# A change to a kernel

A Trainium2 kernel in raw Bass. Each change is traced through the code before it is run; then its result is given, and at the end why.

## The inputs

From the reference program:

~~~python
kernel_name = 'mk_adaln_d1_jaxref_r8_f7d8bc'
~~~

The reference program's inputs, by name, type and shape:

~~~text
L0_attn_x: float32 [16, 512, 128]
L0_attn_Win: float32 [128, 256]
L0_attn_bin_: float32 [256]
L0_attn_Bp: float32 [256, 16]
L0_attn_Cp: float32 [16, 256]
L0_attn_Dp: float32 [256]
L0_attn_Wout: float32 [256, 128]
L0_attn_bout: float32 [128]
L0_ffn_Wr: float32 [128, 8]
L0_ffn_br: float32 [8]
L0_ffn_W1: float32 [8, 128, 512]
L0_ffn_b1: float32 [8, 512]
L0_ffn_g1: float32 [8, 512]
L0_ffn_be1: float32 [8, 512]
L0_ffn_W2: float32 [8, 512, 128]
L0_ffn_b2: float32 [8, 128]
L0_ffn_g2: float32 [8, 128]
L0_ffn_be2: float32 [8, 128]
L0_c: float32 [16, 128]
L0_wmod: float32 [128, 768]
~~~

## The kernel

This version passes the check below. Parts that the changes do not touch are left out, as marked.

~~~python
from contextlib import ExitStack
import concourse.bass as bass
from concourse import mybir
def adaln_ssm_moe_kernel(nc, x_in, win_in, bin_in, bp_in, cp_in, dp_in, wout_in, bout_in, wr_in, br_in,
                         w1_in, b1_in, g1_in, be1_in, w2_in, b2_in, g2_in, be2_in, c_in, wmod_in, out):
    F32, F32R, BF16 = mybir.dt.float32, mybir.dt.float32r, mybir.dt.bfloat16
    I32, U32 = mybir.dt.int32, mybir.dt.uint32
    ALU = mybir.AluOpType
    ACT = mybir.ActivationFunctionType
    AX = mybir.AxisListType.X
    B, L, D = x_in.shape
    P = 128
    J = L // P
    T = B * L
    NT = T // P
    DI, NS = bp_in.shape
    CI = DI // P
    E, _, F = w1_in.shape
    CF = F // P
# ... lines 20 to 26 left out
    ROW = D + 2
# ... lines 28 to 32 left out
    assert ROUND1 % 8 == 0 and GROUP_ENDS[-1] == B and max(ROUND1, ROUND2) <= P
    assert D == P and B % 8 == 0 and E * CF == 4 * J * TOPK
    x_v = x_in.rearrange("b l d -> (b l) d").rearrange("(n p) d -> p n d", p=P)
# ... lines 36 to 42 left out
    with ExitStack() as ctx:
        def sb(name, shape, dt=F32):
            return ctx.enter_context(nc.sbuf_tensor(name, shape, dt))
        def sem(name):
            return ctx.enter_context(nc.semaphore(name))
        bank = [ctx.enter_context(nc.psum_tensor(f"bank{n}", [P, 512], F32)) for n in range(8)]
        X = sb("X", [P, NT, D])
        W1hi = sb("W1hi", [P, E, F], F32R)
        W1lo = sb("W1lo", [P, E, F], F32R)
# ... lines 52 to 62 left out
        wmod = sb("wmod", [P, 6 * D])
# ... lines 64 to 75 left out
        c_sb = setup_rows[0]
        c_act = setup_rows[1]
        cT = sb("cT", [P, B])
        mod = sb("mod", [P, 5, B])
        mod_sign = sb("mod_sign", [P, B])
        mod_abs = sb("mod_abs", [P, B])
        ga_bout = sb("ga_bout", [P, B])
        gb_raw = sb("gb_raw", [B, D])
        gb_sign = setup_rows[2]
        gb_abs = setup_rows[3]
# ... lines 86 to 90 left out
        b2_rows = shifts_flat[0:2, 2 * E * D:3 * E * D].rearrange("p (e d) -> p e d", e=E)
        w2_sums = means[0:2, 0:E, :]
        b1hi = sb("b1hi", [E, F], F32R)
        b1_parts = sb("b1_parts", [P, E, F], F32R)
# ... lines 95 to 98 left out
        before = sb("before", [P, P], BF16)
# ... lines 100 to 108 left out
        padding = sb("padding", [P, ROW])
# ... lines 110 to 117 left out
        assert L == F
# ... lines 119 to 152 left out
        w1_raw = [shifts_flat[:, q * W1E * F:(q + 1) * W1E * F].rearrange("p (e f) -> p e f", e=W1E) for q in range(2)]
# ... lines 154 to 174 left out
        v0 = [wmod[:, n * D:(n + 1) * D] for n in range(2)]
# ... lines 176 to 179 left out
        vs = [wmod[:, (2 + n) * D:(3 + n) * D] for n in range(4)] + [sb(f"vs_{n}", [P, D])[:] for n in range(4, VS)]
# ... lines 181 to 183 left out
        COUNTS = slice(2 * J * E, 2 * J * E + E)
# ... lines 185 to 188 left out
        LAST = B - 1
        HALF = J // 2
# ... lines 191 to 193 left out
        assert all(tiles_for(b) + 8 <= (EARLY_TURN + b - 1) * 8 for b in range(EARLY))
        early01 = [t[:].rearrange("p c l -> p (c l)").rearrange("p (j k) -> p j k", j=J) for t in xi]
        early_gb = [t[:, :].rearrange("p (j d) -> p j d", j=J) for t in scan]
        second_gb = [t[:, :].bitcast(F32).rearrange("p (j d) -> p j d", j=J) for t in spare_gb]
        idle_rows = rows_ring[:].rearrange("p k j r -> p (k j r)")
        late01 = {11: early01[1],
                  12: idle_rows[:, 0:J * TOPK * D].rearrange("p (j k) -> p j k", j=J),
                  13: idle_rows[:, J * TOPK * D:2 * J * TOPK * D].rearrange("p (j k) -> p j k", j=J),
                  14: mixT_both[:].rearrange("p q l -> p (q l)").rearrange("p (j k) -> p j k", j=J),
                  15: W2[:].rearrange("p e d -> p (e d)")[:, 0:J * TOPK * D].rearrange("p (j k) -> p j k", j=J)}
        late_gb = {11: second_gb[0], 12: second_gb[1], 13: early_gb[1], 14: second_gb[0], 15: early_gb[0]}
        late_total = {b: bank[b % 4][:].rearrange("p (j d) -> p j d", j=J) for b in range(EARLY, LAST)}
        assert EARLY == 11 and LAST == 15 and GROUP_ENDS[-2] == LAST
# ... lines 207 to 213 stand in the diff
        shifts_loaded = [sem(f"shifts_loaded{n}") for n in range(SLOTS)]
        b2_loaded = sem("b2_loaded")
        w1hi_ready, w1lo_ready = sem("w1hi_ready"), sem("w1lo_ready")
        spare_stored = sem("spare_stored")
        pool_consts = sem("pool_consts")
        dve_setup, act_setup, pe_setup = sem("dve_setup"), sem("act_setup"), sem("pe_setup")
        gb_stored, gb_loaded, b1_stored = sem("gb_stored"), sem("gb_loaded"), sem("b1_stored")
        (n1_ready, t1_done, h1T_ready, xi0_done, xi1_done, xi0_ready, xi1_ready, z_done,
         scan_ready, mix_ready, mix_done) = [sem(n) for n in (
             "n1_ready", "t1_done", "h1T_ready", "xi0_done", "xi1_done", "xi0_ready", "xi1_ready", "z_done",
             "scan_ready", "mix_ready", "mix_done")]
        (x1_ready, n2_ready, t2_done, h2T_ready, back_done, logit_done, rows_ready, logit_ready, best_ready,
         besti_ready, hot_ready, hots_ready, carry_ready, rank_done, placed_ready, slot_ready,
         ids_ready) = [sem(n) for n in (
# ... lines 228 to 230 left out
        mv_ready, ve_ready, guess_ready, nm_ready = [sem(n) for n in ("mv_ready", "ve_ready", "guess_ready", "nm_ready")]
        newton = [[sem(f"{what}{n}_ready") for what in ("sq", "hv", "rs")] for n in range(2)]
        cube_ready = sem("cube_ready")
        stats_ready, first_stats_ready = sem("stats_ready"), sem("first_stats_ready")
        rows_stored = [sem(f"rows_stored{k}") for k in range(RING)]
        sums_done, sums_copied, sums_stored, sums_loaded, w2_ready = (
            sem("sums_done"), sem("sums_copied"), sem("sums_stored"), sem("sums_loaded"), sem("w2_ready"))
        count_done, counts_ready, table_step, spread_ready, spread_done, table_ready, padding_stored = (
            sem("count_done"), sem("counts_ready"), sem("table_step"), sem("spread_ready"), sem("spread_done"),
            sem("table_ready"), sem("padding_stored"))
        hrow_loaded = [sem(f"hrow_loaded{n}") for n in range(SLOTS)]
        (t3_done, h3hi_ready, h3lo_ready, h_done, r_ready, tr_done, rT_ready, y_done, stf_ready, v0_ready, v_ready, sty_ready,
         vg_ready, vs_ready, y_ready, target_ready) = [sem(n) for n in (
             "t3_done", "h3hi_ready", "h3lo_ready", "h_done", "r_ready", "tr_done", "rT_ready", "y_done", "stf_ready", "v0_ready",
             "v_ready", "sty_ready", "vg_ready", "vs_ready", "y_ready", "target_ready")]
        mve_ready, sde_ready, rse_ready = sem("mve_ready"), sem("sde_ready"), sem("rse_ready")
        results_stored = [sem(f"results_stored{n}") for n in range(RESULTS)]
        late_loaded = {b: sem(f"late_loaded{b}") for b in range(EARLY, B)}
        last_half_loaded = sem("last_half_loaded")
        late_gb_ready, late_total_done, late_out_ready, last_sum_ready, last_gb_ready, last_out_ready = (
            sem("late_gb_ready"), sem("late_total_done"), sem("late_out_ready"), sem("last_sum_ready"), sem("last_gb_ready"), sem("last_out_ready"))
        out_stored = sem("out_stored")
        lead_ready, half_gate_ready, gates_ready, last_y_ready = sem("lead_ready"), sem("half_gate_ready"), sem("gates_ready"), sem("last_y_ready")
        early_loaded = [sem(f"early_loaded{q}") for q in range(2)]
        early_y0g_ready, early_sum_ready, early_gb_ready, early_out_ready = (
            sem("early_y0g_ready"), sem("early_sum_ready"), sem("early_gb_ready"), sem("early_out_ready"))
        block = ctx.enter_context(nc.Block())
        PER = 16 * J * TOPK
        def on(i, n):
            return not isinstance(i, int) or 0 <= i < n
# ... lines 261 to 263 left out
        assert B % RING == 0 and E == B // 2
        def stored(b, k):
            return (b - k) * (PER // RING)
        def norms(s):
            return slice(0 if on(s - 1, EXPERT_TILES) else 1, 2 if on(s - 4, EXPERT_TILES) else 1)
# ... lines 269 to 271 left out
        def run_tiles(step):
            for s in range(FIRST2, LAST2 + 1):
                step(s, s % TURN)
        def early_batch(s):
            b = s // TURN - EARLY_TURN if isinstance(s, int) else -1
            return b if 0 <= b < EARLY else None
        def wide(ap):
            return ap.rearrange("p (o d) -> p o d", o=1)
        def tiles(b):
# ... lines 281 to 290 stand in the diff
            sp.dma_start(cp[:], cp_in).then_inc(small_loaded, 16)
            sp.dma_start(bcol[:], bin_in.rearrange("(c p) -> p c", p=P), allow_slow_non_contiguous=True).then_inc(small_loaded, 16)
            sp.dma_start(dcol[:], dp_in.rearrange("(c p) -> p c", p=P), allow_slow_non_contiguous=True).then_inc(small_loaded, 16)
# ... lines 294 to 311 stand in the diff
            for n in range(2, E // W1E):
                load_w1(n)
            sp.wait_ge(dve_setup, SETUP_GB)
            sp.dma_start(gates_d.rearrange("o (b d) -> (o b) d", b=B), gb_raw[:]).then_inc(gb_stored, 16)
            sp.wait_ge(sums_copied, 1)
            sp.dma_start(sums_d, w2_sums).then_inc(sums_stored, 16)
            sp.dma_start(shifts_d[:, 0:D].rearrange("(o e) d -> o e d", o=1), w2_sums[0:1, :, :]).then_inc(shifts_stored, 16)
            sp.wait_ge(sums_stored, 16)
            sp.wait_ge(shifts_stored, 16)
# ... lines 321 to 327 stand in the diff
            for n in range(NSPARE):
                sp.dma_start(rows_d[SPARE + n * P:SPARE + (n + 1) * P, :], padding[:]).then_inc(spare_stored, 16)
            for n, src in ((0, g2_in), (1, be2_in)):
                sp.dma_start(second_gains[n], src).then_inc(second_gains_loaded, 16)
            sp.wait_ge(second_gains_loaded, 32)
            for n in range(2):
                sp.dma_start(shifts_d[:, (1 + n) * D:(2 + n) * D], second_gains[n]).then_inc(shifts_stored, 16)
            sp.wait_ge(shifts_stored, 48)
            sp.wait_ge(w1lo_ready, E // W1E)
# ... lines 337 to 343 left out
            def load_shifts(i):
# ... lines 345 to 347 left out
                sp.dma_start(shifts[:, i % SLOTS, :], shifts_d[bass.ds(e, 1), :].broadcast_to([P, 3 * D])).then_inc(shifts_loaded[i % SLOTS], 16)
# ... lines 349 to 360 left out
            sp.dma_start(gb_rows[:], gates_d.rearrange("o (b d) -> o b d", b=B).broadcast_to([P, B, D])).then_inc(gb_loaded, 16)
            sp.wait_ge(counts_ready, 1)
            for e in range(E):
                n = sp.value_load(cnt_i[0:1, GROUPS - 1, e:e + 1], min_val=0, max_val=T)
                sp.dma_start(rows_d[bass.ds(n + e * REGION, P), :], padding[:]).then_inc(padding_stored, 16)
# ... lines 366 to 381 left out
            def store_early(b):
                sp.wait_ge(early_out_ready, (b + 1) * J)
                sp.dma_start(out_v[:, tiles(b), :], X[:, tiles(b), :]).then_inc(out_stored, 16)
# ... lines 385 to 409 left out
            def store_late(b):
                sp.wait_ge(late_out_ready, b - EARLY + 1)
                sp.dma_start(out_v[:, tiles(b), :], X[:, tiles(b), :]).then_inc(out_stored, 16)
            def store_last(h):
                sp.wait_ge(last_out_ready, h + 1)
                half = slice(LAST * J + h * HALF, LAST * J + (h + 1) * HALF)
                sp.dma_start(out_v[:, half, :], X[:, half, :]).then_inc(out_stored, 16)
            for b in range(EARLY, LAST - 1):
                store_late(b)
            store_last(0)
            store_late(LAST - 1)
            store_last(1)
            sp.wait_ge(out_stored, 16 * (B + 1))
        @block.gpsimd
        def _(pool):
            nc.gpsimd.iota(offs[:], pattern=[[1, P]], base=0, channel_multiplier=-1).then_inc(pool_consts, 1)
            nc.gpsimd.iota(iota_ei[:], pattern=[[1, E]], base=0, channel_multiplier=0).then_inc(pool_consts, 1)
# ... lines 427 to 435 stand in the diff
                PIECES = 4
                width = F // PIECES
                for m in range(PIECES):
                    cut = slice(m * width, (m + 1) * width)
                    nc.gpsimd.tensor_copy(W1hi[:, part, cut], w1_raw[n % 2][:, :, cut]).then_inc(w1hi_ready, 1)
                for m in range(PIECES):
                    cut = slice(m * width, (m + 1) * width)
                    pool.wait_ge(w1hi_ready, n * PIECES + m + 1)
                    ins = nc.gpsimd.tensor_tensor(W1lo[:, part, cut], w1_raw[n % 2][:, :, cut], W1hi[:, part, cut], ALU.subtract)
# ... lines 445 to 464 left out
            def add_shift(i, n, first):
# ... lines 466 to 469 left out
                nc.gpsimd.tensor_tensor(wide(y[k][:]), wide(vs[n % VS]), shifts[:, n:n + 1, 2 * D:3 * D], ALU.add).then_inc(y_ready, 1)
# ... lines 471 to 490 left out
            def early_out_of(b, j):
                x_part = X[:, b * J + j:b * J + j + 1, :]
                pool.wait_ge(early_gb_ready, b * J + j + 1)
                nc.gpsimd.tensor_tensor(x_part, x_part, early_gb[b % 2][:, j:j + 1, :], ALU.add).then_inc(early_out_ready, 1)
# ... lines 495 to 513 left out
                store_rows((B - 1) % RING, n)
            turn_of_results(0, TURN, True)
            for turn in range(1, EXPERT_TILES // TURN):
                turn_of_results(turn, TURN, False)
            turn_of_results(EXPERT_TILES // TURN, EXPERT_TILES % TURN, False)
            for i in range(LAST_SHIFTED - 1, EXPERT_TILES):
                store_results(i, i % TURN)
                if i < LAST_SHIFTED + 1:
                    early_gb_of(EARLY - 1, i - LAST_SHIFTED + 3)
            for j in range(J):
# ... lines 524 to 531 stand in the diff
                nc.scalar.activation(b1hi[:], b1f[:], ACT.Copy).then_inc(act_setup, 1)
                nc.scalar.activation(onesr[:], onesf[:], ACT.Copy).then_inc(act_setup, 1)
            def normalise(b, dst, x_tiles, rs_, nm_, ready):
                for j in range(J):
                    ins = nc.scalar.activation(dst[:, j:j + 1, :], X[:, bass.ds(b * J + j, 1), :], ACT.Identity,
                                               bias=nm_[:, x_tiles + j:x_tiles + j + 1],
                                               scale=rs_[:, x_tiles + j:x_tiles + j + 1])
                ins.then_inc(ready, 1)
            def mixer_step(s, q, e, k):
                if on(s - 1, B):
                    act.wait_ge(scan_ready, s)
                    nc.scalar.activation(mixT[1 - q][:], scan[1 - q][:], ACT.Identity, bias=ga_bout[:, bass.ds(s - 1, 1)],
                                         scale=mod[:, 2, bass.ds(s - 1, 1)]).then_inc(mix_ready, 1)
# ... lines 545 to 547 left out
                if on(s, B):
                    act.wait_ge(xi0_done, s + 1)
                    nc.scalar.activation(xi[q][:, 0, :], bank[1][:], ACT.Silu, bias=bcol[:, 0:1]).then_inc(xi0_ready, 1)
                    act.wait_ge(xi1_done, s + 1)
                    nc.scalar.activation(xi[q][:, 1, :], bank[2][:], ACT.Silu, bias=bcol[:, 1:2]).then_inc(xi1_ready, 1)
                if on(s - 2, B):
                    act.wait_ge(t2_done, s - 1)
                    nc.scalar.activation(h2T[q][:], bank[6][:], ACT.Identity, bias=mod[:, 3, bass.ds(s - 2, 1)],
                                         scale=mod[:, 4, bass.ds(s - 2, 1)]).then_inc(h2T_ready, 1)
                if on(s + 1, B):
# ... lines 558 to 564 stand in the diff
                                         scale=mod[:, 1, bass.ds(s + 1, 1)]).then_inc(h1T_ready, 1)
                if on(s - 2, B):
                    act.wait_ge(back_done, s - 1)
                    k2 = (k - 2) % RING
                    if on(s - 2 - RING, B):
                        act.wait_ge(rows_stored[k2], stored(s - 2, k2))
                    nc.scalar.activation(rows[k2][:, :, 0:D], bank[6][:].rearrange("p (j d) -> p j d", j=J),
                                         ACT.Copy).then_inc(rows_ready, 1)
                if isinstance(s, int) and s == -1:
                    split_b1()
# ... lines 575 to 578 left out
            def early_y0g(b, j):
# ... lines 580 to 585 left out
                nc.scalar.activation(y0g[b % 2][:, j, :], early01[b % 2][:, j, 0:D], ACT.Copy,
                                     scale=gate[:, 0, b * J + j:b * J + j + 1]).then_inc(early_y0g_ready, 1)
            def late_y0g(b, groups):
# ... lines 589 to 591 left out
                for j in groups:
                    nc.scalar.activation(y0g[b % 2][:, j, :], late01[b][:, j, 0:D], ACT.Copy,
                                         scale=gate[:, 0, b * J + j:b * J + j + 1]).then_inc(early_y0g_ready, 1)
            def expert_step(s, n):
                q = n % 2
                if on(s + 1, EXPERT_TILES):
                    act.wait_ge(t3_done, s + 2)
                    nc.scalar.activation(h3hi[1 - q][:], bank[7 - q][:, 0:P], ACT.Copy).then_inc(h3hi_ready, 1)
# ... lines 600 to 607 left out
                if on(s - 1, EXPERT_TILES):
                    act.wait_ge(tr_done, s)
                    nc.scalar.activation(rT[1 - q][:], bank[3 * q][:], ACT.Copy).then_inc(rT_ready, 1)
                if on(s - 6, LAST_SHIFTED):
# ... lines 612 to 615 left out
                    nc.scalar.activation(vs[(n - 6) % VS], vg[q][:], ACT.Copy, scale=rse[q][:, 1:2]).then_inc(vs_ready, 1)
# ... lines 617 to 628 left out
            def write_late(b):
                act.wait_ge(late_total_done, b - EARLY + 1)
                nc.scalar.activation(X[:, tiles(b), :], late_total[b], ACT.Copy).then_inc(late_out_ready, 1)
# ... lines 632 to 634 left out
                    write_late(b - 2)
            write_late(LAST - 2)
            late_y0g(LAST, range(HALF))
            act.wait_ge(last_half_loaded, 16)
            late_y0g(LAST, range(HALF, J))
            write_late(LAST - 1)
        @block.vector
        def _(dve):
            vec = nc.vector
            done = [0]
# ... lines 645 to 651 stand in the diff
            vec.tensor_scalar(base_e[:], iota_ei[:], float(REGION), None, ALU.mult)
            vec.tensor_copy(token[:], token_i[:])
            vec.tensor_scalar(own_tile[:], offs[:, 0:1], -1.0, None, ALU.mult)
            vec.memset(begin_row[:, EE:EE + 1], float(SPARE))
            vec.memset(hots[0][:, J, :], 0.0)
            vec.tensor_scalar(region[0:P // 2, :], iota_ei[0:P // 2, :], float(REGION // P - 1), None, ALU.mult)
            vec.tensor_scalar(region[P // 2:P, :], iota_ei[P // 2:P, :], float(REGION // P + 1), None, ALU.mult)
            vec.memset(onesf[:], 1.0)
            vec.memset(ones_e[:], 1.0)
            vec.memset(eps[:], EPS)
            mark(vec.memset(padding[:], 0.0))
            dve.wait_ge(dve_setup, 1)
            mark(vec.memset(padding[:, D:D + 1], NOWHERE))
            assert done[0] == SETUP_PADDING
# ... lines 666 to 689 stand in the diff
                vec.tensor_scalar(be1_g1m[:, :, 1], bank[5][:, 0:E * CF], 1.0 / F, None, ALU.mult)
                mark(vec.tensor_copy(be1_g1m[:, :, 0], bank[5][:, E * CF:2 * E * CF]))
                assert done[0] == SETUP_SUMS
                dve.wait_ge(act_setup, 2)
                mark(vec.tensor_tensor(b1lo[:], b1f[:], b1hi[:], ALU.subtract))
                assert done[0] == SETUP_END
            ticks = [0]
            def link(ins):
                ins.then_inc(table_step, 1)
                ticks[0] += 1
                dve.wait_ge(table_step, ticks[0])
            def spread_table(parts):
                ends_, past_, hop_, jump_ = [t[:, 0:parts] for t in (ends, past, hop, jump)]
                link(vec.tensor_tensor_scan(ends_, ones_e[:, 0:parts], nt_f[:, 0:parts], 0.0, ALU.mult, ALU.add))
                vec.tensor_scalar(past_, ends_, own_tile[:], None, ALU.is_le)
                link(vec.scalar_tensor_tensor(hop_, ends_, own_tile[:], jump_, ALU.is_le, ALU.mult))
                vec.tensor_reduce(own_e[:], past_, axis=AX, op=ALU.add)
                link(vec.tensor_reduce(own_hop[:], hop_, axis=AX, op=ALU.add))
                link(vec.scalar_tensor_tensor(own_row[:], own_tile[:], float(P), own_hop[:], ALU.mult, ALU.add))
                if parts > E:
                    vec.tensor_reduce(own_turn[:], past[:, E - 1:parts - E:E], axis=AX, op=ALU.add)
                    link(vec.tensor_tensor(own_row[:], own_row[:], begin_row[:, 0:1], ALU.add))
                    link(vec.scalar_tensor_tensor(own_e[:], own_turn[:], -float(E), own_e[:], ALU.mult, ALU.add))
                vec.tensor_scalar(spread[:, 0, :], ident[:], own_e[:], None, ALU.mult)
                vec.tensor_scalar(spread[:, 1, :], ident[:], own_row[:], None, ALU.mult).then_inc(spread_ready, 1)
            def round1_table():
# ... lines 716 to 719 left out
                link(vec.tensor_scalar(jump[:, 0:E], nt_f[:, 0:E], -float(P), float(REGION), ALU.mult, ALU.add))
                spread_table(E)
                link(vec.scalar_tensor_tensor(hop[:, 0:E], full[:, E:2 * E], float(ROUND1), ends[:, 0:E], ALU.add, ALU.subtract))
                link(vec.scalar_tensor_tensor(full[:, 0:E], hop[:, 0:E], 0.0, full[:, E:2 * E], ALU.max, ALU.min))
            def round2_table():
# ... lines 725 to 727 left out
                link(vec.tensor_scalar(cnt[:], cnt_i[:].rearrange("p g e -> p (g e)"), float(P - 1), None, ALU.add))
# ... lines 729 to 732 left out
                link(vec.scalar_tensor_tensor(
                    begin_row[:, 0:EE].rearrange("p (g e) -> p g e", e=E), full[:, 0:EE].rearrange("p (g e) -> p g e", e=E), float(P),
                    base_e[:].rearrange("p (o e) -> p o e", o=1).broadcast_to([P, GROUPS, E]), ALU.mult, ALU.add))
                link(vec.tensor_tensor(step_of[:], begin_row[:, 1:EE + 1], begin_row[:, 0:EE], ALU.subtract))
                link(vec.scalar_tensor_tensor(jump[:], nt_f[:], -float(P), step_of[:], ALU.mult, ALU.add))
                spread_table(EE)
            def write_table(of, begin, end):
                tile_of, row_of = of[:, P:P + end - begin], of[:, 2 * P:2 * P + end - begin]
                vec.tensor_copy(tile_e[:, begin:end], tile_of)
                vec.tensor_scalar(experts[:, begin:end], tile_of, float(E - 1), None, ALU.min)
                vec.tensor_copy(tile_row[:, begin:end], row_of).then_inc(table_ready, 1)
            def mixer_step(s, q, e, k):
                p = 1 - q
                both = slice(0 if on(s - 1, B) else J, 2 * J if on(s + 2, B) else J)
                a, b, c = s - 1, s + 2, s - 3
                k3 = (k - 3) % RING
                any_norm = on(a, B) or on(b, B)
# ... lines 750 to 757 stand in the diff
                if on(c, B):
                    dve.wait_ge(logit_done, c + 1)
                    vec.tensor_tensor(logit[p][:], bank[7][:, 0:J * E].rearrange("p (j e) -> p j e", j=J),
                                      br[:].rearrange("p (o e) -> p o e", o=1).broadcast_to([P, J, E]),
                                      ALU.add).then_inc(logit_ready, 1)
                if on(c, B):
                    dve.wait_ge(logit_ready, c + 1)
                    dve.nop(nofuse=True)
                    for j in range(J):
                        ins = vec.max(best[:, c * J + j, :], logit[p][:, j, :])
# ... lines 768 to 781 left out
                if on(c, B):
                    dve.wait_ge(besti_ready, c + 1)
                    vec.tensor_tensor(
                        hot[p][:], iota_e[:].rearrange("p (a b e) -> p a b e", a=1, b=1).broadcast_to([P, J, TOPK, E]),
                        besti[p][:, :, 0:TOPK].rearrange("p j (k o) -> p j k o", o=1).broadcast_to([P, J, TOPK, E]),
# ... lines 787 to 791 left out
                    vec.tensor_tensor(hots[p][:, 0:J, :], hot[p][:, :, 0, :], hot[p][:, :, 1, :], ALU.add).then_inc(hots_ready, 1)
                    vec.tensor_copy(rows[k3][:, :, D + 1], besti[p][:, :, 0]).then_inc(ids_ready, 1)
                if on(a, B):
                    xa = X[:, tiles(a), :]
                    dve.wait_ge(mix_done, s)
                    vec.tensor_tensor(xa, xa, bank[5][:].rearrange("p (j d) -> p j d", j=J), ALU.add).then_inc(x1_ready, 1)
                if on(a, B):
                    dve.wait_ge(x1_ready, s)
                    dve.nop(nofuse=True)
                    for j in range(J):
                        ins = vec.bn_stats(st[q][:, j, :], X[:, bass.ds(a * J + j, 1), :])
# ... lines 803 to 817 left out
                def refine(n):
                    if any_norm:
# ... lines 820 to 823 left out
                        vec.scalar_tensor_tensor(rs[q][:, both], hv[q][:, both] if n else sq[q][:, both], 1.5 * 0.375 if n else 5.0,
                                                 rs[q][:, both], ALU.add, ALU.mult).then_inc(newton[n][2], 1)
# ... lines 826 to 831 left out
                if any_norm:
                    dve.wait_ge(mv_ready, s + 3)
                    vec.tensor_scalar(ve[q][:, both], mv[q][:, both, 1], EPS, None, ALU.add).then_inc(ve_ready, 1)
                if any_norm:
# ... lines 836 to 840 left out
                    vec.tensor_scalar(rs[q][:, both].bitcast(I32), ve[q][:, both].bitcast(I32), -0.5, float(0x5F3759DF),
                                      ALU.mult, ALU.add).then_inc(guess_ready, 1)
                square(0)
                times_v(0)
                if on(c, B):
                    dve.wait_ge(rank_done, c + 1)
                    if isinstance(c, int) and c in GROUP_ENDS[:-1]:
                        vec.tensor_copy(cnt_i[:, GROUP_ENDS.index(c), :], bank[7][:, COUNTS])
                    if isinstance(c, int) and c == ROUND1_BATCHES + 1:
                        write_table(bank[7], 0, ROUND1)
                    vec.tensor_tensor(placed[p][:], hot[p][:],
                                      bank[7][:, J * E:2 * J * E].rearrange("p (j o e) -> p j o e", j=J, o=1)
                                      .broadcast_to([P, J, TOPK, E]), ALU.mult).then_inc(placed_ready, 1)
                cube()
                refine(0)
                if on(c, B):
                    with nc.allow_low_precision(reason="a whole number up to 64"):
                        vec.tensor_reduce(hots[q][:, J, :], hots[p][:].rearrange("p j e -> p e j"), axis=AX,
                                          op=ALU.add).then_inc(carry_ready, 1)
                square(1)
                if on(c, B):
                    dve.wait_ge(placed_ready, c + 1)
                    with nc.allow_low_precision(reason="one whole number below 2**24 and zeros"):
                        vec.tensor_reduce(slot[k3][:], placed[p][:], axis=AX, op=ALU.add).then_inc(slot_ready, 1)
                times_v(1)
                refine(1)
                if any_norm:
                    dve.wait_ge(newton[1][2], s + 3)
                    vec.scalar_tensor_tensor(nm[q][:, both], mv[q][:, both, 0], -1.0, rs[q][:, both], ALU.mult,
                                             ALU.mult).then_inc(nm_ready, 1)
                if on(s - 3, B):
                    if isinstance(s, int) and s == 3:
                        dve.wait_ge(sums_loaded, 16)
                    for m in range(2):
                        n = (s - 3) * 2 + m
# ... lines 876 to 892 stand in the diff
            dve.wait_ge(pe_setup, 3)
            mark(vec.tensor_tensor(cpT[:], bank[3][:, 0:CI * NS].rearrange("p (c s) -> p c s", c=CI), bp[:], ALU.mult))
            dve.wait_ge(dve_setup, SETUP_GB + 1)
            mark(vec.tensor_reduce(ccol[:], cpT[:], axis=AX, op=ALU.add))
            dve.wait_ge(dve_setup, SETUP_GB + 2)
            vec.tensor_scalar(fcol[:], dcol[:], -DECAY, None, ALU.mult)
            mark(vec.tensor_tensor(ecol[:], ccol[:], dcol[:], ALU.add))
            dve.wait_ge(dve_setup, SETUP_GB + 3)
            for ch in range(CI):
                vec.tensor_scalar(wz[:, ch, :], wout[:, ch, :], ecol[:, ch:ch + 1], None, ALU.mult)
                ins = vec.tensor_scalar(wv[:, ch, :], wout[:, ch, :], fcol[:, ch:ch + 1], None, ALU.mult)
            mark(ins)
            assert done[0] == SETUP_MIX
# ... lines 906 to 911 left out
            def target_of(i, n, first):
# ... lines 913 to 915 left out
                vec.scalar_tensor_tensor(target[n][:], hrow[n][:, D + 1:D + 2], tile_e[:, i:i + 1],
                                         hrow[n][:, D:D + 1], ALU.not_equal, ALU.add).then_inc(target_ready, 1)
            def last_y(i, p, n5):
# ... lines 919 to 922 left out
                vec.scalar_tensor_tensor(wide(y[k][:]), wide(vg[p][:]), rse[p][:, 1:2], shifts[:, n5:n5 + 1, 2 * D:3 * D],
                                         ALU.mult, ALU.add).then_inc(last_y_ready, 1)
            def expert_step(s, n):
                q, p = n % 2, 1 - n % 2
                if on(s - 3, EXPERT_TILES):
# ... lines 928 to 931 left out
                    vec.scalar_tensor_tensor(wide(v0[p]), wide(bank[4 + p][:, 0:D]), rse[q][:, 0:1],
                                             shifts[:, n3:n3 + 1, 0:D], ALU.mult, ALU.add).then_inc(v0_ready, 1)
# ... lines 934 to 975 left out
                if isinstance(s, int) and s == 0:
                    round2_table()
                if isinstance(s, int) and s == 4:
                    all_gates()
                if isinstance(s, int) and s == 2:
# ... lines 981 to 983 left out
            def all_gates():
                dve.wait_ge(half_gate_ready, 1)
                vec.tensor_scalar(gate[:, 1, :], gate[:, 0, :], -0.5, 0.5, ALU.mult, ALU.add)
                vec.tensor_scalar(gate[:, 0, :], gate[:, 0, :], 0.5, 0.5, ALU.mult, ALU.add).then_inc(gates_ready, 1)
            def early_sum(b, j):
# ... lines 989 to 991 left out
                ins = vec.scalar_tensor_tensor(ysum[b % 2][:, j, :], early01[b % 2][:, j, D:2 * D],
                                               gate[:, 1, b * J + j:b * J + j + 1], y0g[b % 2][:, j, :], ALU.mult, ALU.add)
                ins.then_inc(early_sum_ready, 1)
            def late_sum(b, groups):
                for j in groups:
# ... lines 997 to 1001 left out
                    ins = vec.scalar_tensor_tensor(ysum[b % 2][:, j, :], late01[b][:, j, D:2 * D],
                                                   gate[:, 1, b * J + j:b * J + j + 1], y0g[b % 2][:, j, :], ALU.mult, ALU.add)
# ... lines 1004 to 1008 left out
            def late_gb_of(b):
# ... lines 1010 to 1016 left out
                vec.tensor_tensor(late_gb[b], ysum[b % 2][:], gb_rows[:, b:b + 1, :].broadcast_to([P, J, D]),
# ... lines 1018 to 1023 left out
            for h in range(2):
                part = slice(h * HALF, (h + 1) * HALF)
                x_part = X[:, LAST * J + h * HALF:LAST * J + (h + 1) * HALF, :]
                late_sum(LAST, range(h * HALF, (h + 1) * HALF))
                dve.wait_ge(last_sum_ready, h + 1)
                vec.tensor_tensor(late_gb[LAST][:, part, :], ysum[LAST % 2][:, part, :],
                                  gb_rows[:, LAST:B, :].broadcast_to([P, HALF, D]), ALU.mult).then_inc(last_gb_ready, 1)
                dve.wait_ge(last_gb_ready, h + 1)
                vec.tensor_tensor(x_part, x_part, late_gb[LAST][:, part, :], ALU.add).then_inc(last_out_ready, 1)
        @block.tensor
        def _(pe):
            mm, tr = nc.tensor.matmul, nc.tensor.transpose
            pe.wait_ge(dve_setup, SETUP_PADDING)
# ... lines 1037 to 1045 stand in the diff
            ins.then_inc(pe_setup, 1)
            def gains():
                pe.wait_ge(gains_loaded, 48)
                tr(bank[5][:, 0:E * CF], g1r[:], ident[0:E * CF, 0:E * CF])
                tr(bank[5][:, E * CF:2 * E * CF], be1r[:], ident[0:E * CF, 0:E * CF]).then_inc(pe_setup, 1)
            def sums_of(experts):
                pe.wait_ge(dve_setup, SETUP_SUMS)
                pe.wait_ge(w2_loaded, 16)
                for e in experts:
                    for ch in range(CF):
                        ins = mm(bank[6 + 2 * e // E][0:2, e * D % 512:e * D % 512 + D], be1_g1m[:, e * CF + ch, :],
                                 W2[:, e * CF + ch, :], start=(ch == 0), stop=(ch == CF - 1))
                if e == E - 1:
                    ins.then_inc(sums_done, 1)
# ... lines 1060 to 1063 left out
            def mixer_step(s, q, e, k):
                p = 1 - q
                if on(s, B):
                    pe.wait_ge(h1T_ready, s + 1)
                    mm(bank[1][:], win[:, 0:P], h1T[q][:], start=True, stop=True).then_inc(xi0_done, 1)
                    mm(bank[2][:], win[:, P:2 * P], h1T[q][:], start=True, stop=True).then_inc(xi1_done, 1)
# ... lines 1070 to 1072 left out
                if on(s - 2, B):
                    if isinstance(s, int) and s == 2:
                        pe.wait_ge(sums_copied, 1)
# ... lines 1076 to 1079 left out
                if on(s - 3, B):
                    acc = bank[7][:, J * E:2 * J * E].rearrange("p (j e) -> p j e", j=J)
                    pe.wait_ge(hots_ready, s - 2)
                    if isinstance(s, int) and s - 3 in GROUP_ENDS[:-1]:
                        pe.wait_ge(carry_ready, s - 3)
                        mm(bank[7][:, COUNTS], ones[:], hots[p][:, J, :], start=True, stop=True)
                    if isinstance(s, int) and s - 3 == ROUND1_BATCHES + 1:
                        pe.wait_ge(spread_ready, 1)
                        mm(bank[7][:, P:3 * P], onesf[:], spread[:].rearrange("p t i -> p (t i)"), start=True, stop=True).then_inc(spread_done, 1)
                    mm(acc, before[:], hots[p][:, 0:J, :], start=True, stop=False)
                    mm(acc, ones[:], region[:].rearrange("p (o e) -> p o e", o=1).broadcast_to([P, J, E]), start=False, stop=False)
                    for j in range(J - 1):
                        mm(acc[:, j + 1:J, :], ones[:], hots[p][:, j:j + 1, :].broadcast_to([P, J - 1 - j, E]),
# ... lines 1093 to 1095 left out
                    mm(acc, ones[:], hots[p][:, J:J + 1, :].broadcast_to([P, J, E]),
                       start=False, stop=True).then_inc(rank_done, 1)
                if isinstance(s, int) and s == 0:
                    pe.wait_ge(dve_setup, SETUP_MIX)
                if on(s, B):
                    pe.wait_ge(xi0_ready, s + 1)
                    mm(bank[3][:], wz[:, 0, :], xi[q][:, 0, :], start=True, stop=False)
                    pe.wait_ge(xi1_ready, s + 1)
                    mm(bank[3][:], wz[:, 1, :], xi[q][:, 1, :], start=False, stop=False)
                    mm(bank[3][:, 1:L], wv[:, 0, :], xi[q][:, 0, 0:L - 1], start=False, stop=False)
                    mm(bank[3][:, 1:L], wv[:, 1, :], xi[q][:, 1, 0:L - 1], start=False, stop=True).then_inc(z_done, 1)
# ... lines 1107 to 1109 left out
                if on(s - 2, B):
# ... lines 1111 to 1113 left out
                    for j in range(J):
                        ins = mm(bank[7][:, j * E:(j + 1) * E], h2T[q][:, j * P:(j + 1) * P], wr[:], start=True, stop=True)
                    ins.then_inc(logit_done, 1)
                    transpose_batch(6, lambda j: h2T[q][:, j * P:(j + 1) * P]).then_inc(back_done, 1)
                if isinstance(s, int) and s == -1:
                    gains()
                if isinstance(s, int) and s == 0:
                    sums_of(range(E // 2))
                if isinstance(s, int) and s == 1:
# ... lines 1123 to 1126 left out
            mm(bank[5][:, 0:E], ones[:], hots[B % 2][:, J, :], start=True, stop=True).then_inc(count_done, 1)
# ... lines 1128 to 1139 left out
            def expert_step(s, n):
# ... lines 1141 to 1145 left out
                if on(s, EXPERT_TILES):
# ... lines 1147 to 1151 left out
                    mm(h, onesr[:], b1_parts[:, bass.ds(e, 1), :], start=True, stop=False)
                    mm(h, h3hi[q][:], W1hi[:, bass.ds(e, 1), :], start=False, stop=False)
                    mm(h, h3hi[q][:], W1lo[:, bass.ds(e, 1), :], start=False, stop=False)
                    mm(h, h3lo[q][:], W1hi[:, bass.ds(e, 1), :], start=False, stop=True).then_inc(h_done, 1)
# ... lines 1156 to 1162 left out
                if on(s - 2, EXPERT_TILES):
# ... lines 1164 to 1168 left out
                    for ch in range(CF):
                        ins = mm(acc, rT[q][:, ch * P:(ch + 1) * P], W2[:, bass.ds(e2 * CF + ch, 1), :],
                                 start=(ch == 0), stop=(ch == CF - 1))
                    ins.then_inc(y_done, 1)
                if isinstance(s, int) and s == 1:
                    pe.wait_ge(spread_ready, 2)
                    mm(bank[5][:, P:3 * P], onesf[:], spread[:].rearrange("p t i -> p (t i)"), start=True, stop=True).then_inc(spread_done, 1)
                if isinstance(s, int) and s == 2:
                    pe.wait_ge(table_ready, 2)
            run_tiles(expert_step)
            pe.wait_ge(r_ready, EXPERT_TILES)
            pe.wait_ge(rT_ready, EXPERT_TILES)
            for b in range(EARLY, LAST):
                mm(late_total[b], ident[:], X[:, tiles(b), :], start=True, stop=False)
# ... lines 1183 to 1189 stand in the diff
def kernel(**inputs):
    import numpy as _np
    import concourse.bacc as _bacc
    from concourse.bass_utils import run_bass_kernel_spmd as _run
    nc = _bacc.Bacc("TRN2", target_bir_lowering=False, num_devices=1)
    arrays, args = {}, []
    for name in _INS:
        a = _np.ascontiguousarray(inputs[name])
        arrays[f"in_{name}"] = a
        args.append(nc.dram_tensor(f"in_{name}", a.shape, mybir.dt.from_np(a.dtype), kind="ExternalInput").ap())
# ... lines 1200 to 1204 left out
~~~

## The check

Each version is built for the chip and then run in the instruction-level simulator with its race detector on. The run must end, and the outputs must be finite and agree with the reference within bounds. A version can fail by a data race, a semaphore race, a deadlock, NaN or inf, wrong values, a read of memory that it has not written, or a refusal by the build. The simulator fills memory that was never written with NaN and refuses most reads of bytes that still belong to an earlier tile. The race detector takes semaphore waits and drains, with what follows from them, as order. Queue order serves between TensorE's matmuls and transposes, except in the row-tile case below; on another engine it does not order a compute instruction's write after an earlier compute instruction's read, whatever the distance. It also counts as data races, when nothing orders them, two engines on one PSUM bank and 32-partition quadrant, reads included; two matmuls from different row tiles of one tiling mode into one bank and quadrant; and two Pool instructions in which different Q7 cores both read or both write the same 16 partitions, the cores being counted from each operand's start partition. A wait on an engine's compute instruction covers its earlier compute instructions. Most reads of SBUF or PSUM bytes last written under another tensor's name are refused, padding included.

## Change 1, to the kernel above

~~~diff
--- before.py
+++ after.py
@@ -207,7 +207,8 @@
         XL = B // 2
         x_loaded = [sem(f"x_loaded{n}") for n in range(XL)]
         small_loaded = sem("small_loaded")
-        mod_loaded = sem("mod_loaded")
+        c_loaded, mod_loaded, first_x_loaded = sem("c_loaded"), sem("mod_loaded"), sem("first_x_loaded")
+        b1_zeroed, b2_zeroed = sem("b1_zeroed"), sem("b2_zeroed")
         w1_loaded = [sem(f"w1_loaded{q}") for q in range(2)]
         w2_loaded, gains_loaded, second_gains_loaded, shifts_stored = (
             sem("w2_loaded"), sem("gains_loaded"), sem("second_gains_loaded"), sem("shifts_stored"))
@@ -281,10 +282,10 @@
             return bass.ds(b * J, J)
         @block.sync
         def _(sp):
-            sp.dma_start(c_sb[:], c_in).then_inc(mod_loaded, 16)
+            sp.dma_start(c_sb[:], c_in).then_inc(c_loaded, 16)
             sp.dma_start(wmod[:], wmod_in).then_inc(mod_loaded, 16)
             NX = NT // XL
-            sp.dma_start(X[:, 0:NX, :], x_v[:, 0:NX, :]).then_inc(x_loaded[0], 16)
+            sp.dma_start(X[:, 0:J, :], x_v[:, 0:J, :]).then_inc(first_x_loaded, 16)
             sp.dma_start(win[:], win_in).then_inc(small_loaded, 16)
             sp.dma_start(wout[:], wout_in.rearrange("(c p) d -> p c d", p=P)).then_inc(small_loaded, 16)
             sp.dma_start(bp[:], bp_in.rearrange("(c p) s -> p c s", p=P)).then_inc(small_loaded, 16)
@@ -294,18 +295,19 @@
             sp.dma_start(boutc[:], bout_in.rearrange("(p o) -> p o", o=1), allow_slow_non_contiguous=True).then_inc(small_loaded, 16)
             sp.dma_start(wr[:], wr_in).then_inc(small_loaded, 16)
             sp.dma_start(br[:], br_in.rearrange("(o e) -> o e", o=1).broadcast_to([P, E])).then_inc(small_loaded, 16)
+            sp.dma_start(X[:, J:NX, :], x_v[:, J:NX, :]).then_inc(x_loaded[0], 16)
             sp.dma_start(g1r[:], g1_in.rearrange("e (c p) -> (e c) p", p=P)).then_inc(gains_loaded, 16)
             sp.dma_start(be1r[:], be1_in.rearrange("e (c p) -> (e c) p", p=P)).then_inc(gains_loaded, 16)
             sp.dma_start(b1f[:], b1_in).then_inc(gains_loaded, 16)
-            sp.dma_start(X[:, NX:2 * NX, :], x_v[:, NX:2 * NX, :]).then_inc(x_loaded[1], 16)
             sp.dma_start(W2[:], w2_in.rearrange("e (c p) d -> p (e c) d", p=P)).then_inc(w2_loaded, 16)
             def load_w1(n):
                 if n >= 2:
                     sp.wait_ge(w1lo_ready, n - 1)
                 sp.dma_start(w1_raw[n % 2], w1_in[n * W1E:(n + 1) * W1E].rearrange("e p f -> p e f")).then_inc(w1_loaded[n % 2], 16)
+            sp.dma_start(X[:, NX:2 * NX, :], x_v[:, NX:2 * NX, :]).then_inc(x_loaded[1], 16)
             load_w1(0)
             load_w1(1)
-            sp.wait_ge(pool_consts, 7)
+            sp.wait_ge(b2_zeroed, 1)
             sp.dma_start(b2_rows[0:1, :, :], b2_in.rearrange("(o e) d -> o e d", o=1)).then_inc(b2_loaded, 16)
             for n in range(2, XL):
                 sp.dma_start(X[:, n * NX:(n + 1) * NX, :], x_v[:, n * NX:(n + 1) * NX, :]).then_inc(x_loaded[n], 16)
@@ -321,7 +323,7 @@
             sp.dma_start(means[:, 0:E, :], sums_d[1:2].broadcast_to([P, E, D])).then_inc(sums_loaded, 16)
             sp.wait_ge(dve_setup, SETUP_END)
             sp.wait_ge(act_setup, 2)
-            sp.wait_ge(pool_consts, 7)
+            sp.wait_ge(b1_zeroed, 1)
             sp.dma_start(b1_parts[0:1, :, :].bitcast(F32), b1hi[:].bitcast(F32)).then_inc(b1_stored, 16)
             sp.dma_start(b1_parts[1:2, :, :].bitcast(F32), b1lo[:].bitcast(F32)).then_inc(b1_stored, 16)
             sp.wait_ge(dve_setup, SETUP_PADDING)
@@ -427,9 +429,8 @@
             nc.gpsimd.iota(token_i[:], pattern=[[TOPK * P, NT]], base=0, channel_multiplier=TOPK).then_inc(pool_consts, 1)
             nc.gpsimd.memset(decay[:], DECAY).then_inc(pool_consts, 1)
             nc.gpsimd.memset(ones[:], 1.0).then_inc(pool_consts, 1)
-            nc.gpsimd.memset(b2_rows, 0.0).then_inc(pool_consts, 1)
-            nc.gpsimd.memset(b1_parts[:].bitcast(F32), 0.0).then_inc(pool_consts, 1)
-            pool.wait_ge(pool_consts, 7)
+            pool.wait_ge(dve_setup, SETUP_PADDING)
+            nc.gpsimd.memset(b2_rows, 0.0).then_inc(b2_zeroed, 1)
             for n in range(E // W1E):
                 part = slice(n * W1E, (n + 1) * W1E)
                 pool.wait_ge(w1_loaded[n % 2], n // 2 * 16 + 16)
@@ -524,8 +525,12 @@
                 early_out_of(EARLY - 1, j)
         @block.scalar
         def _(act):
-            act.wait_ge(mod_loaded, 32)
+            act.wait_ge(c_loaded, 16)
             nc.scalar.activation(c_act[:], c_sb[:], ACT.Silu).then_inc(act_setup, 1)
+            act.wait_ge(dve_setup, SETUP_PADDING)
+            for e in range(E):
+                ins = nc.scalar.activation(b1_parts[:, e, :], padding[:, 0:1].broadcast_to([P, F]), ACT.Copy)
+            ins.then_inc(b1_zeroed, 1)
             def split_b1():
                 act.wait_ge(gains_loaded, 48)
                 act.wait_ge(dve_setup, SETUP_PADDING)
@@ -558,7 +563,7 @@
                     act.wait_ge(nm_ready, s + 2)
                     normalise(s + 1, n1[1 - q], J, rs[1 - q], nm[1 - q], n1_ready)
                 if isinstance(s, int) and s == -1:
-                    act.wait_ge(dve_setup, SETUP_GB)
+                    act.wait_ge(dve_setup, SETUP_MOD)
                 if on(s + 1, B):
                     act.wait_ge(t1_done, s + 2)
                     nc.scalar.activation(h1T[1 - q][:], bank[0][:], ACT.Identity, bias=mod[:, 0, bass.ds(s + 1, 1)],
@@ -645,7 +650,7 @@
             def mark(ins):
                 ins.then_inc(dve_setup, 1)
                 done[0] += 1
-            dve.wait_ge(pool_consts, 6)
+            dve.wait_ge(pool_consts, 5)
             vec.tensor_scalar(ident[:], offs[:], 0.0, None, ALU.is_equal)
             vec.tensor_scalar(before[:], offs[:], 0.0, None, ALU.is_gt)
             vec.tensor_copy(iota_e[:], iota_ei[:])
@@ -666,24 +671,26 @@
             dve.wait_ge(pe_setup, 1)
             mark(vec.tensor_copy(cT[:], bank[0][:, 0:B]))
             assert done[0] == SETUP_CT
-            dve.wait_ge(pe_setup, 2)
-            m = bank[1][:, 0:5 * B].rearrange("p (m b) -> p m b", m=5)
-            vec.tensor_copy(mod[:, 0, :], m[:, 0, :])
-            vec.tensor_scalar(mod[:, 1, :], m[:, 1, :], 1.0, None, ALU.add)
-            vec.tensor_copy(mod[:, 3, :], m[:, 3, :])
-            vec.tensor_scalar(mod[:, 4, :], m[:, 4, :], 1.0, None, ALU.add)
-            vec.tensor_scalar(mod_sign[:], m[:, 2, :], 0.0, 2.0, ALU.is_ge, ALU.mult)
-            mark(vec.tensor_scalar(gb_sign[:], bank[2][0:B, 0:D], 0.0, 2.0, ALU.is_ge, ALU.mult))
-            dve.wait_ge(dve_setup, 4)
-            vec.tensor_scalar(mod_sign[:], mod_sign[:], -1.0, None, ALU.add)
-            mark(vec.tensor_scalar(gb_sign[:], gb_sign[:], -1.0, None, ALU.add))
-            dve.wait_ge(dve_setup, 5)
-            vec.tensor_tensor(mod_abs[:], mod_sign[:], m[:, 2, :], ALU.mult)
-            mark(vec.tensor_tensor(gb_abs[:], gb_sign[:], bank[2][0:B, 0:D], ALU.mult))
-            dve.wait_ge(dve_setup, 6)
-            vec.scalar_tensor_tensor(mod[:, 2, :], mod_abs[:], 0.25, mod_sign[:], ALU.max, ALU.mult)
-            mark(vec.scalar_tensor_tensor(gb_raw[:], gb_abs[:], 0.25, gb_sign[:], ALU.max, ALU.mult))
-            assert done[0] == SETUP_GB
+            def first_mods():
+                dve.wait_ge(pe_setup, 2)
+                m = bank[4][:, 0:5 * B].rearrange("p (m b) -> p m b", m=5)
+                vec.tensor_copy(mod[:, 0, :], m[:, 0, :])
+                vec.tensor_scalar(mod[:, 1, :], m[:, 1, :], 1.0, None, ALU.add)
+                vec.tensor_copy(mod[:, 3, :], m[:, 3, :])
+                mark(vec.tensor_scalar(mod[:, 4, :], m[:, 4, :], 1.0, None, ALU.add))
+                assert done[0] == SETUP_MOD
+                vec.tensor_scalar(mod_sign[:], m[:, 2, :], 0.0, 2.0, ALU.is_ge, ALU.mult)
+                mark(vec.tensor_scalar(gb_sign[:], bank[4][0:B, D:2 * D], 0.0, 2.0, ALU.is_ge, ALU.mult))
+                dve.wait_ge(dve_setup, 5)
+                vec.tensor_scalar(mod_sign[:], mod_sign[:], -1.0, None, ALU.add)
+                mark(vec.tensor_scalar(gb_sign[:], gb_sign[:], -1.0, None, ALU.add))
+                dve.wait_ge(dve_setup, 6)
+                vec.tensor_tensor(mod_abs[:], mod_sign[:], m[:, 2, :], ALU.mult)
+                mark(vec.tensor_tensor(gb_abs[:], gb_sign[:], bank[4][0:B, D:2 * D], ALU.mult))
+                dve.wait_ge(dve_setup, 7)
+                vec.scalar_tensor_tensor(mod[:, 2, :], mod_abs[:], 0.25, mod_sign[:], ALU.max, ALU.mult)
+                mark(vec.scalar_tensor_tensor(gb_raw[:], gb_abs[:], 0.25, gb_sign[:], ALU.max, ALU.mult))
+                assert done[0] == SETUP_GB
             def gains_setup():
                 dve.wait_ge(pe_setup, 4)
                 vec.tensor_copy(g1T[:], bank[5][:, 0:E * CF])
@@ -750,8 +757,16 @@
                 if on(a, B):
                     dve.wait_ge(z_done, s)
                     vec.tensor_tensor_scan(scan[p][:], decay[:], bank[3][:], 0.0, ALU.mult, ALU.add).then_inc(scan_ready, 1)
+                if isinstance(s, int) and s == 2:
+                    dve.wait_ge(sums_done, 1)
+                    dve.wait_ge(b2_loaded, 16)
+                    for half in range(2):
+                        part = slice(half * E // 2, (half + 1) * E // 2)
+                        ins = vec.tensor_tensor(w2_sums[:, part, :], bank[6 + half][0:2, :].rearrange("k (e d) -> k e d", d=D),
+                                                b2_rows[:, part, :], ALU.add)
+                    ins.then_inc(sums_copied, 1)
                 if on(b, B):
-                    dve.wait_ge(x_loaded[b * XL // B], 16)
+                    dve.wait_ge(x_loaded[b * XL // B] if b else first_x_loaded, 16)
                     for j in range(J):
                         ins = vec.bn_stats(st[q][:, J + j, :], X[:, bass.ds(b * J + j, 1), :])
                     ins.then_inc(first_stats_ready, 1)
@@ -876,17 +891,10 @@
                         ins = vec.scalar_tensor_tensor(W2[:, bass.ds(n, 1), :], W2[:, bass.ds(n, 1), :], g1T[:, bass.ds(n, 1)],
                                                        means[:, bass.ds(e - 2 + q, 1), :], ALU.mult, ALU.subtract)
                     ins.then_inc(w2_ready, 1)
-                if isinstance(s, int) and s == 1:
-                    dve.wait_ge(sums_done, 1)
-                    dve.wait_ge(b2_loaded, 16)
-                    for half in range(2):
-                        part = slice(half * E // 2, (half + 1) * E // 2)
-                        ins = vec.tensor_tensor(w2_sums[:, part, :], bank[6 + half][0:2, :].rearrange("k (e d) -> k e d", d=D),
-                                                b2_rows[:, part, :], ALU.add)
-                    ins.then_inc(sums_copied, 1)
                 if isinstance(s, int) and c == ROUND1_BATCHES:
                     round1_table()
             mixer_step(FIRST1, 0, FIRST1 // 2, FIRST1 % RING)
+            first_mods()
             dve.wait_ge(dve_setup, SETUP_GB)
             dve.wait_ge(small_loaded, 16 * 9)
             vec.tensor_scalar(ga_bout[:], mod[:, 2, :], boutc[:], None, ALU.mult)
@@ -1037,9 +1045,10 @@
             pe.wait_ge(act_setup, 1)
             tr(bank[0][:, 0:B], c_act[:], ident[0:B, 0:B]).then_inc(pe_setup, 1)
             pe.wait_ge(dve_setup, SETUP_CT)
+            pe.wait_ge(mod_loaded, 16)
             for n in range(5):
-                mm(bank[1][:, n * B:(n + 1) * B], wmod[:, n * D:(n + 1) * D], cT[:], start=True, stop=True)
-            mm(bank[2][0:B, 0:D], cT[:], wmod[:, 5 * D:6 * D], start=True, stop=True).then_inc(pe_setup, 1)
+                mm(bank[4][:, n * B:(n + 1) * B], wmod[:, n * D:(n + 1) * D], cT[:], start=True, stop=True)
+            mm(bank[4][0:B, D:2 * D], cT[:], wmod[:, 5 * D:6 * D], start=True, stop=True).then_inc(pe_setup, 1)
             pe.wait_ge(small_loaded, 16 * 9)
             for ch in range(CI):
                 ins = tr(bank[3][:, ch * NS:(ch + 1) * NS], cp[:, ch * P:(ch + 1) * P], ident[0:NS, 0:NS])
@@ -1183,7 +1192,7 @@
             for b in range(EARLY, LAST):
                 pe.wait_ge(late_gb_ready, b - EARLY + 1)
                 mm(late_total[b], ident[:], late_gb[b], start=False, stop=True).then_inc(late_total_done, 1)
-SETUP_PADDING, SETUP_CT, SETUP_GB, SETUP_MIX, SETUP_SUMS, SETUP_END = 2, 3, 7, 11, 12, 13
+SETUP_PADDING, SETUP_CT, SETUP_MOD, SETUP_GB, SETUP_MIX, SETUP_SUMS, SETUP_END = 2, 3, 4, 8, 12, 13, 14
 _INS = ['L0_attn_x', 'L0_attn_Win', 'L0_attn_bin_', 'L0_attn_Bp', 'L0_attn_Cp', 'L0_attn_Dp', 'L0_attn_Wout',
         'L0_attn_bout', 'L0_ffn_Wr', 'L0_ffn_br', 'L0_ffn_W1', 'L0_ffn_b1', 'L0_ffn_g1', 'L0_ffn_be1', 'L0_ffn_W2',
         'L0_ffn_b2', 'L0_ffn_g2', 'L0_ffn_be2', 'L0_c', 'L0_wmod']
~~~

### Trace

1. Hunks in order.
 - Semaphores: `c_loaded`, `first_x_loaded`, `b1_zeroed`, `b2_zeroed` added.
 - SP loads: `c_sb` and `wmod` get separate semaphores; X tiles 0..J-1 load first, J..NX-1 after the small loads, NX..2NX-1 after W2.
 - SP waits: `pool_consts` 7 becomes `b2_zeroed` and `b1_zeroed`.
 - Pool: the `b1_parts` memset goes, the `b2_rows` memset waits for `SETUP_PADDING`, and the wait for 7 goes.
 - ACT: waits `c_loaded`, then zeroes `b1_parts` from `padding`; at s=-1 it waits `SETUP_MOD`.
 - DVE: initial wait 5; the modulation work becomes `first_mods`, called after `mixer_step(FIRST1...)`, reading bank 4; the sums copy moves from the end of s=1 into s=2; batch 0 waits `first_x_loaded`.
 - PE: waits `mod_loaded` 16; modulation matmuls go to bank 4.
 - Constants: `SETUP_MOD` 4, the rest plus one.

2. Shapes. The asserts give D=128 and E=B//2; `E * CF == 4 * J * TOPK`, L=F, so CF=J. This gives E=4*TOPK. The [P,512] banks hold J tiles of 128, so J=4, L=512; two choices per token give E=8, B=16, NT=64, XL=8, NX=8.

3. X loads. Can a batch be read before it lands? Batch 0 is tiles 0-3 and waits `first_x_loaded` 16. Batch 1 has `1*8//16` = 0, so it waits `x_loaded[0]` for tiles 4-7. Batch 2 waits `x_loaded[1]` for 8-15; batch 15 waits `x_loaded[7]`. ACT's `normalise` follows through `nm_ready`. Every printed read is covered by `if b else first_x_loaded`.

4. Conditioning. `act.wait_ge(c_loaded, 16)` covers `c_sb`. The first reader of `wmod` is PE, which now has `pe.wait_ge(mod_loaded, 16)`. One DMA increments each semaphore, so 16 means fully landed, as the Trainium skill's DMA page requires. The later v0/vs views of `wmod` are written long after `pe_setup` 2 was seen by DVE.

5. Pool constants. Is 5 enough? Increments are `offs`, `iota_ei`, `token_i`, `decay`, `ones`: exactly five, and old numbers 6 and 7 were the two memsets. DVE's 5 thus covers all it reads. The removed Pool wait of 7 stood ahead of the W1 split, which reads `w1_raw` and `W1hi` under `w1_loaded` and `w1hi_ready`, not the constants. The memset on partitions 0-1 and the copies all start at partition 0, so the core mapping agrees.

6. `b2_rows`. Pool waits for `dve_setup` 2; DVE reaches 2 after pool_consts 5, already issued by Pool, so no cycle. SP waits `b2_zeroed` 1, then writes row 0. DVE waits `b2_loaded` 16; row 1's zeros are ordered through Pool, SP, DMA, DVE. Is SP held up harmfully? It has already issued batches 0 to 3 and two W1 loads. Closed.

7. `b1_parts`. `padding[:, 0:1].broadcast_to([P, F])` is a step-0 SBUF read of shape [128,512], and the output `b1_parts[:, e, :]` matches it. ACT writes F32R elsewhere the same way in kind (`b1hi` by a Copy), and SBUF read and write are legal for ScalarE. Column 0 of `padding` is 0.0; only column D gets `NOWHERE`. Mark 2 is waited for, and it covers the memset too. The last of eight Copies increments `b1_zeroed`; that wait covers the earlier seven. SP then stores rows 0 and 1. The zeros in rows 2-127 reach PE behind the same chain, provided PE waits `b1_stored`, whose line is left out and not altered.

8. DVE marks. Padding 1 and 2; `cT` 3; `mod[:, 4]` 4 = `SETUP_MOD`; `gb_sign` 5; minus one 6; abs 7; `gb_raw` 8 = `SETUP_GB`. Internal waits 5, 6, 7 match the preceding marks. Then `cpT` 9, `ccol` 10, `ecol` 11, `wv` 12 = `SETUP_MIX`; sums 13; end 14. The waits `SETUP_GB + 1..3` are 9, 10, 11. All agree.

9. Early release of ACT. `h1T` at s=-1 reads `mod[:, 0]` and `mod[:, 1]`, both before mark 4. Does anything need `mod[:, 2]` or `ga_bout`? `mixT` at s=1 waits `scan_ready` 1, issued by DVE after `SETUP_GB` and the `ga_bout` write, so a wait on it covers both. `mod[:, 3]` and `mod[:, 4]` precede mark 4.

10. Delayed `first_mods`. DVE at FIRST1=-2 (b=0) does only the norm chain, on `first_x_loaded` and its own semaphores, in the printed lines; no bank is read. PE meanwhile reaches pe_setup 3 by itself. ACT at s=-1 needs `nm_ready` 1, from FIRST1, then dve_setup 4, which needs pe_setup 2. No cycle. `setup_rows` is defined in left-out lines; if it aliased a mixer buffer, `gb_sign` and `gb_abs` could meet an ACT or PE access earlier than before. No printed line shows such an alias.

11. Bank 4. Columns 0-79 hold five [128,16] products and columns 128-255 the [16,128] product; the bank is 512 wide. Each has `start=True, stop=True`. The PSUM page says the start clears bits, not data, and nothing accumulates here. DVE reads after pe_setup 2. Does PE or ACT touch bank 4 concurrently? Printed mixer banks are 0 (t1), 1, 2 (xi), 3 (z), 5 (mix, gains), 6 and 7; bank 4 appears in expert steps, long after. This is also why ACT's xi reads of banks 1 and 2 cannot collide with `gb_sign` work. One operand per DVE op is in PSUM, the other in SBUF at partition 0.

12. Sums move. Is there a cycle at s=2? PE finishes `sums_of` at s=1 (`sums_done`), after z of batch 1. DVE at s=2 first waits `z_done` 2, given by PE at s=1, then `sums_done`. PE at s=2 needs `h1T_ready` 3: ACT s=1 with `nm_ready` for batch 2, produced by DVE at s=0. PE then waits `sums_copied` before banks 6 and 7 are rewritten. DVE's `mix_done` 2 is waited for after the copy is issued. Closed.

13. Bank collision and consumers. Banks 6 and 7 gain new writes only in `on(s - 2)` or later blocks, the first guarded by `pe.wait_ge(sums_copied, 1)`. SP, waiting on `sums_copied`, stores and broadcasts into `means`; DVE waits `sums_loaded` in s=3, which SP can satisfy without anything from DVE past s=2. `w2_sums` is rewritten by the DMA only after `sums_stored` and `shifts_stored`.

14. Semaphore growth is four on a total that cannot be formed from the printed lines; the skill gives 256 per NeuronCore. `small_loaded` still has nine DMAs for `16 * 9`, and `act_setup` keeps 1 for `c_act` and 2 for `b1hi`.

15. Forecast. No fault was reached. The riskiest new access is the bank-4 read overlapping the running mixer; it closes on `dve.wait_ge(pe_setup, 2)` and on no printed mixer instruction using bank 4. The residual risk is the unseen definition of `setup_rows`. A pass is expected.

Verdict before the run: it passes the check (chance of passing: 86 in 100).

### Result

The version passed the check.

## Why change 1 passed

A near version failed with a data race:

~~~text
PsumBankConflict: PSUM bank conflict (core 0): PE WRITE(bank1) and the earlier DVE READ(bank1) both use PSUM bank 1, partitions 0-31, and nothing orders them: the earlier instruction is DVE instruction #43 and engine PE is only synchronized with DVE instructions through #38.
Prior Instruction I-8815 : DVE TensorTensor wait:S[dve_setup]>=6 out=[dt.float32@mod_abs_set:[[16, 128], [1, 16]]] in=[dt.float32@mod_sign_set:[[16, 128], [1, 16]], dt.float32@bank1_set+32:[[512, 128], [1, 16]]] op=AluOpType.mult 
[cut]
~~~

From that version to this one:

~~~diff
--- before.py
+++ after.py
@@ -674,5 +674,5 @@
             def first_mods():
                 dve.wait_ge(pe_setup, 2)
-                m = bank[1][:, 0:5 * B].rearrange("p (m b) -> p m b", m=5)
+                m = bank[4][:, 0:5 * B].rearrange("p (m b) -> p m b", m=5)
                 vec.tensor_copy(mod[:, 0, :], m[:, 0, :])
                 vec.tensor_scalar(mod[:, 1, :], m[:, 1, :], 1.0, None, ALU.add)
@@ -681,5 +681,5 @@
                 assert done[0] == SETUP_MOD
                 vec.tensor_scalar(mod_sign[:], m[:, 2, :], 0.0, 2.0, ALU.is_ge, ALU.mult)
-                mark(vec.tensor_scalar(gb_sign[:], bank[2][0:B, 0:D], 0.0, 2.0, ALU.is_ge, ALU.mult))
+                mark(vec.tensor_scalar(gb_sign[:], bank[4][0:B, D:2 * D], 0.0, 2.0, ALU.is_ge, ALU.mult))
                 dve.wait_ge(dve_setup, 5)
                 vec.tensor_scalar(mod_sign[:], mod_sign[:], -1.0, None, ALU.add)
@@ -687,5 +687,5 @@
                 dve.wait_ge(dve_setup, 6)
                 vec.tensor_tensor(mod_abs[:], mod_sign[:], m[:, 2, :], ALU.mult)
-                mark(vec.tensor_tensor(gb_abs[:], gb_sign[:], bank[2][0:B, 0:D], ALU.mult))
+                mark(vec.tensor_tensor(gb_abs[:], gb_sign[:], bank[4][0:B, D:2 * D], ALU.mult))
                 dve.wait_ge(dve_setup, 7)
                 vec.scalar_tensor_tensor(mod[:, 2, :], mod_abs[:], 0.25, mod_sign[:], ALU.max, ALU.mult)
@@ -1048,6 +1048,6 @@
             pe.wait_ge(mod_loaded, 16)
             for n in range(5):
-                mm(bank[1][:, n * B:(n + 1) * B], wmod[:, n * D:(n + 1) * D], cT[:], start=True, stop=True)
-            mm(bank[2][0:B, 0:D], cT[:], wmod[:, 5 * D:6 * D], start=True, stop=True).then_inc(pe_setup, 1)
+                mm(bank[4][:, n * B:(n + 1) * B], wmod[:, n * D:(n + 1) * D], cT[:], start=True, stop=True)
+            mm(bank[4][0:B, D:2 * D], cT[:], wmod[:, 5 * D:6 * D], start=True, stop=True).then_inc(pe_setup, 1)
             pe.wait_ge(small_loaded, 16 * 9)
             for ch in range(CI):
~~~

The likeliest break is the earlier release of ACT: `act.wait_ge(dve_setup, SETUP_MOD)` lets `h1T` go out at mark 4, while `first_mods` still reads the modulation products up to the mark 7 operations. `h1T_ready` then admits the batch-0 `mm(bank[1][:], win[:, 0:P], h1T[q][:], ...)`.

The near version kept `m` in `bank[1]`. Its message names exactly this: a PE write of bank 1 against DVE #43, the `mod_abs` operation with `dve_setup>=6`, PE being ordered only through #38. Counting back over `mod_sign`, `gb_sign`, `mod_sign`, `gb_sign` puts #38 at the `mod[:, 4, :]` operation that raises mark 4. Bank 2 had the same exposure through `gb_abs` and the second xi matmul (likely; the message names only bank 1).

Here both products sit in `bank[4]`, which no printed mixer instruction uses. The expert steps use it later, after PE has passed `pe.wait_ge(dve_setup, SETUP_MIX)` at s = 0; mark 12 covers every `first_mods` read. In the kernel before the change, bank 1 was safe because ACT waited for `SETUP_GB`, after all those reads. The deciding rule, two engines unordered on one bank and quadrant, is in the check and the message, and the Trainium skill's PSUM page calls it a hardware error.

The trace in hindsight. The forecast was right. Step 11 decided it, with step 9 seeing the early release that made the bank matter. No step that the forecast rests on proved false; step 1's "the rest plus one" holds only for the marks after `SETUP_MOD`, since `SETUP_PADDING` and `SETUP_CT` stay at 2 and 3, as step 8 counts them.

Step 11 is thin: it closes the later expert use of bank 4 with "long after", which is no order; `pe.wait_ge(dve_setup, SETUP_MIX)` supplies it. It also tests ACT's reads of banks 1 and 2 rather than the PE writes that the near version's message names.

Steps 7 and 10 rested on left-out lines: the PE wait for `b1_stored` and the definition of `setup_rows`. The pass settles both for the simulator, and with them the moved sums copy of step 12; none of it is settled for the chip.

To carry over. When a consumer's wait is lowered to an earlier mark, list the PSUM reads that the producer still makes after that mark and check that no engine released by the wait touches those banks before a later wait covers them.
